# A change to a kernel

A Trainium2 kernel in raw Bass. Each change is traced through the code before it is run; then its result is given, and at the end why.

## The inputs

From the reference program:

~~~python
kernel_name = 'mk_adj_preln_d4_adj_r2_2b6bec'
~~~

The reference program's inputs, by name, type and shape:

~~~text
x: float32 [8192, 128]
adj: int32 [8192, 8192]
L0_gnn_W: float32 [128, 128]
L0_gnn_a: float32 [256, 1]
L1_gnn_W: float32 [128, 128]
L1_gnn_a: float32 [256, 1]
L2_gnn_W: float32 [128, 128]
L2_gnn_a: float32 [256, 1]
L3_gnn_W: float32 [128, 128]
L3_gnn_a: float32 [256, 1]
~~~

## The kernel

This version passes the check below. Parts that the changes do not touch are left out, as marked.

~~~python
from contextlib import ExitStack
import numpy as np
import concourse.bass as bass
from concourse import mybir
P = 128
F = 128
N = 8192
BLOCKS = 4
W = P * BLOCKS
GROUPS = N // W
LAST = GROUPS - 1
KT = N // P
CHUNKS = 4
JC = KT // CHUNKS
WORDS = W // 16
# ... lines 16 to 19 left out
PT = 8
PIECES = KT // PT * BLOCKS
QP = PIECES // CHUNKS
ADJ_RING = 4
BIN_RING = 8
# ... lines 25 to 30 stand in the diff
ALPHA = 0.2
EPS = 1e-5
THR = 1e-4
LIFT = 2.0 ** 64
STEEP = 4.0
# ... lines 36 to 40 left out
ONE_SWEEP = (1, 2)
EARLY = KT - 2 * BLOCKS
# ... lines 43 to 45 left out
F16 = mybir.dt.float16
U16 = mybir.dt.uint16
U8 = mybir.dt.uint8
I32 = mybir.dt.int32
ALU = mybir.AluOpType
# ... lines 51 to 56 stand in the diff
        self.tiles = slice(0, EARLY) if early else slice(0, KT)
        self.rows = slice(0, BLOCKS) if early else slice(0, KT)
        self.maximum = n + 1 if layer < 3 else n + 3
WHOLE = {0: Start(0, 0), 3: Start(5, 3)}
SOON = {1: Start(1, 1, True), 2: Start(3, 2, True)}
LATE = {1: Start(2, 1), 2: Start(4, 2)}
class Rows:
    def __init__(self, layer, value, unit=False, into=None):
        self.layer, self.value, self.unit = layer, value, unit
        self.blocks = 1 if unit else BLOCKS
        self.parity = 0 if unit else value % 2
        self.half = value if unit else value // 2
        self.tiles = bass.ds(value, 1) if unit else slice(value * BLOCKS, (value + 1) * BLOCKS)
        self.into = bass.ds(into, 1) if unit and into is not None else self.tiles
        self.to = REPROJECT if unit else layer + 1
        self.swept = None if unit else layer * GROUPS + value
        self.two = not unit and value == 0 and layer in ONE_SWEEP
        self.final = not unit and value == LAST and layer == LAYERS - 1
        self.by_dma = not unit and layer < 3 and value < LAST
# ... lines 76 to 81 stand in the diff
    def at(self, base):
        self.base, self.n = base, 0
    def did(self, ins):
        self.n += 1
        ins.then_inc(self.sem, 1)
# ... lines 87 to 91 left out
def need(eng, sem, n):
    if n > 0:
        eng.wait_ge(sem, n)
def every_group(layer, body, tail):
    groups = [Rows(layer, v) for v in range(GROUPS)]
    before = Rows(layer - 1, LAST) if layer in ONE_SWEEP else None
    for v, g in enumerate(groups):
        body(g, groups[v - 1] if v else before)
    if layer + 1 not in ONE_SWEEP:
        tail(groups[-1])
def values_made(layer, tile, again=False):
    base = {0: 0, 1: KT, 2: 2 * KT + EARLY, 3: 3 * KT + 2 * EARLY}[layer]
    return (base + (KT if again else 0) + tile) // SUB + 1
def ahead(v, c):
    return (v, c + LEAD) if c + LEAD < CHUNKS else (v + 1, c + LEAD - CHUNKS)
def build(nc, x, adj, ws, avs, out):
# ... lines 108 to 118 left out
    adj_pieces = adj.rearrange("(g h p o) (k c) -> g k h o p c", h=2, p=P, o=2, c=PT * P)
    degree_rows = nc.dram_tensor("degree_rows", (N,), F32).ap()
    with ExitStack() as ctx:
# ... lines 122 to 125 left out
        def sem(name):
            return ctx.enter_context(nc.semaphore(name))
        bits = sb("bits", [P, GROUPS, KT, WORDS], U16)
        vals = sb("vals", [P, KT, F + 2], F32)
        wh1 = sb("wh1", [P, KT + 1, F + 2], F32)
        mask = sb("mask", [P, 2, JC, W], U8)
        adj_int = sb("adj_int", [P, ADJ_RING, PT * P], I32)
        adj_pairs = sb("adj_pairs", [P, BIN_RING // 2, PT * P], F16)
# ... lines 134 to 147 left out
        packer = sb("packer", [P, BLOCKS, WORDS], F16)
# ... lines 149 to 151 left out
        S = sb("S", [P, 1], F32)
# ... lines 153 to 157 left out
        R = sb("R", [P, KT], F32)
# ... lines 159 to 164 left out
        degree_parts = sb("degree_parts", [P, KT, KT // PT], F32)
# ... lines 166 to 180 left out
        nm = sb("nm", [P, BLOCKS], F32)
        acc = [ps(f"acc{k}", [P, 2, 512]) for k in range(2)]
        ps_bc = ps("ps_bc", [P, 512])
        ps_wh = ps("ps_wh", [P, 2, 512])
        ps_pack = ps("ps_pack", [P, 512])
# ... lines 186 to 191 stand in the diff
        wh = wh1[:, 0:KT, 0:F]
        wh_and_spare = wh1[:, :, 0:F]
        ps_tr = ps_wh[:, 0, :]
        ps_s = ps_wh[:, 1, :]
        ps_mean = ps_wh[:, 1, 2 * P:2 * P + F]
        projected = ps_wh[:, :, 0:2 * (F + 2)].rearrange("p a (b f) -> p a b f", b=2)
        mask_words = flat(mask).bitcast(U16).rearrange("p (a b k w) -> p a b k w", a=2, b=JC, k=PLANES)
        adj_bytes = flat(adj_pairs).bitcast(U8).rearrange("p (r c o) -> p r c o", c=PT * P, o=2)
        after_layer_0 = flat(adj_pairs).bitcast(F32)
# ... lines 201 to 208 left out
        late_sums = [ps_pack[:, b * (F + 2):(b + 1) * (F + 2)] for b in range(3)] + [ps_bc[:, 0:F + 2]]
        ps_row_late = ps_tr
        h_halves = flat(h).bitcast(U16).rearrange("p (b f o) -> p b f o", b=BLOCKS, o=2)
        hT_halves = flat(hT).bitcast(U16).rearrange("p (b f o) -> p b f o", b=BLOCKS, o=2)
        halves, turned = flat(hT).bitcast(U16), flat(h).bitcast(U16)
        summed_up = h
        vals_of_trip = after_layer_0[:, 1024:1024 + TRIP * (F + 1)].rearrange("p (t f) -> p t f", t=TRIP)
        validb_of_trip = flat(adj_pairs).bitcast(BF16)[:, 2 * 1600:2 * 1600 + TRIP]
        mask_of_unit = flat(adj_int).bitcast(BF16)[:, 0:TRIP * P].rearrange("p (t i) -> p t i", i=P)
        q_of_unit = flat(q)[:, 0:TRIP * P].rearrange("p (n i) -> p n i", i=P)
        kept_of_unit = flat(q).bitcast(U8)[:, 8 * TRIP * P:9 * TRIP * P].rearrange("p (t i) -> p t i", i=P)
        nothing = packer[:, :, :].rearrange("p b w -> p (b w)")
# ... lines 221 to 233 left out
        wT_done = sem("wT_done")
        wT_copied = sem("wT_copied")
        wa_done = sem("wa_done")
        wa_copied = sem("wa_copied")
        adj_in = [sem(f"adj_in{k}") for k in range(ADJ_RING)]
# ... lines 239 to 244 stand in the diff
        smax_ready = sem("smax_ready")
        S_ready = sem("S_ready")
        numbered = sem("numbered")
        h_mean_ready = sem("h_mean_ready")
        mean_done = sem("mean_done")
# ... lines 250 to 282 left out
        x_in_0 = [sem(f"x_in_0_{c}") for c in range(CHUNKS)]
# ... lines 284 to 330 left out
        block = ctx.enter_context(nc.Block())
        @block.sync
        def _(sp):
            def load_x(c):
                t = slice(c * JC, (c + 1) * JC)
# ... lines 336 to 351 stand in the diff
                sp.dma_start(xin[:, :, :], by_group(sources[k])[v]).then_inc(x_in[k][v % 2], 16)
            def store(g):
                sp.wait_ge(x_new[g.layer], g.value + 1)
                sp.dma_start(by_group(targets[g.layer])[g.value], xnew[:, :, :]).then_inc(x_out[g.layer][g.parity], 16)
            def load_next_rows(g):
                sp.wait_ge(x_out[g.layer][g.parity], g.half * 16 + 16)
                load_rows(g.layer, g.value + 1)
            def turn_halves(g):
                n = g.layer * LAST + g.value + 1
                sp.wait_ge(halves_ready, 2 * n)
                sp.dma_start_transpose(turned.rearrange("p (n r) -> p n r", r=P), halves[:, :]).then_inc(turned_in, 16)
            def store_r(k):
                sp.wait_ge(rT_copied, k + 1)
                sp.dma_start(rows[k], r_rows).then_inc(rows_out, 16)
                sp.wait_ge(rows_out, 16 * (k + 1))
# ... lines 367 to 387 stand in the diff
            def turn_degrees():
                sp.wait_ge(degree_ready, 1)
                sp.dma_start(degree_rows.rearrange("(h p o) -> p h o", p=P, o=2),
                             degree[:, :].rearrange("p (h o) -> p h o", o=2)).then_inc(degree_out, 16)
                sp.wait_ge(degree_out, 16)
                sp.dma_start(degree[:, :], degree_rows.rearrange("(t p) -> p t", p=P), allow_slow_non_contiguous=True)\
                    .then_inc(degree_in, 16)
            def transfers(g, before):
                if g.layer == 1 and g.value == 4:
                    turn_degrees()
                if g.two:
                    store(before)
                    all_stored(before.layer)
# ... lines 401 to 403 left out
                if g.value < LAST:
                    load_row(g.layer, g.value + 1)
                if g.layer == 2 and g.value == 0:
                    sp.wait_ge(wh_ready[2], GROUPS)
                    sp.dma_start(whole(wh2), wh).then_inc(redo_stored, 16)
                if g.value > 0:
                    store(before)
                    load_next_rows(before)
                    if before.by_dma:
                        turn_halves(before)
            def store_halves(g):
                for a in range(2):
                    m = slice(2 * a, 2 * a + 2)
                    sp.wait_ge(half_new, a + 1)
                    sp.dma_start(by_group(targets[g.layer])[g.value][:, m, :], xnew[:, m, :]).then_inc(half_out, 16)
            for k in range(LAYERS):
# ... lines 420 to 423 left out
                if last:
                    sp.wait_ge(x_out[k][0], 16 * (GROUPS // 2))
                    sp.wait_ge(x_out[k][1], 16 * (GROUPS // 2 - 1))
                    sp.wait_ge(half_out, 2 * 16)
                elif k + 1 not in ONE_SWEEP:
                    all_stored(k)
                if k == 2:
                    sp.wait_ge(redo_known, 1)
                    units = sp.value_load(redo_counts[0:1, 0:1], min_val=1, max_val=KT)
                    spare = sp.value_load(redo_counts[0:1, 2:3], min_val=0, max_val=KT)
                    with sp.Fori(0, units) as u:
                        sp.wait_ge(redo_stored, u * 16 + 16)
                        sp.dma_start(xin[:, 0, :], by_tile(xs)[u]).then_inc(unit_x_in, 16)
                        sp.dma_start(wh_rows[:, :], by_tile(wh2)[u]).then_inc(unit_wh_in, 16)
                        sp.wait_ge(unit_x_new, u + 1)
                        sp.dma_start(by_tile(x3)[(u + spare) % (KT + 1)], xnew[:, 0, :]).then_inc(redo_stored, 16)
                    sp.wait_ge(redo_stored, units * 16 + 16)
        @block.gpsimd
        def _(pool):
# ... lines 443 to 446 left out
            nc.gpsimd.memset(packer[:, :, :], 0.0).then_inc(consts_ready, 1)
# ... lines 448 to 452 left out
            for h in range(2):
                for m in range(4):
                    nc.gpsimd.affine_select(out=packer[:, h, :], in_=packer[:, h, :], compare_op=ALU.not_equal,
                                            fill=float(2 ** (4 * h + m)), base=-WORDS * m,
                                            pattern=[[-1, WORDS]], channel_multiplier=1).then_inc(consts_ready, 1)
# ... lines 458 to 466 left out
            for n, to in enumerate([scales(st)[0][:, :] for st in starts] + [found[:, 0:1], found[:, 1:2], S[:, :]]):
                pool.wait_ge(smax_ready, n + 1)
                nc.gpsimd.partition_all_reduce(to, smax[:, :], P, RMAX).then_inc(S_ready, 1)
                if n == LATE[1].n:
                    for t in range(KT):
                        nc.gpsimd.memset(number[:, t:t + 1], float(t + 1)).then_inc(numbered, 1)
                    pool.wait_ge(adj_packed, GROUPS * PIECES)
                    nc.gpsimd.memset(packer[:, :, :], 0.0).then_inc(nothing_ready, 1)
        @block.vector
        def _(dve):
# ... lines 477 to 481 left out
            def variance(st, g, n):
# ... lines 483 to 492 left out
                else:
                    nc.vector.tensor_scalar(ve[:, m], ve[:, m], 1.0 / F, EPS, ALU.mult, ALU.add)\
                        .then_inc(var_ready[g.to], 1)
            def normal_scales(st, g, n):
                m = slice(0, g.blocks)
                if n == 0:
                    dve.wait_ge(sd_ready[g.to], g.value + 1)
# ... lines 500 to 510 left out
                else:
                    nc.vector.scalar_tensor_tensor(nm[:, m], mean2[:, m], -0.5, rs[:, m], ALU.mult, ALU.mult)\
                        .then_inc(norm_ready[g.to], 1)
# ... lines 514 to 587 left out
            def start_of_layer(st):
                if st.layer == 0:
                    unpack(Rows(st.layer, 0), 0)
# ... lines 591 to 593 left out
                if st.layer == 3:
                    unpack(Rows(st.layer, 0), 0)
# ... lines 596 to 614 left out
            def planes(words, buf):
                for b in range(PLANES):
                    op, amount = (ALU.logical_shift_left, 6 - b) if b <= 6 else (ALU.logical_shift_right, 1)
                    last = nc.vector.tensor_scalar(mask_words[:, buf, :, b, :], words, amount, ONES, op,
                                                   ALU.bitwise_and)
# ... lines 620 to 626 stand in the diff
                for j in range(JC):
                    t = c * JC + j
                    row, R_ = rrow[:, g.parity, :], R
                    if g.two:
                        st = SOON[g.layer] if t < EARLY else LATE[g.layer]
                        row, R_ = (row, R_early) if t < EARLY else (rrow_late, R)
# ... lines 633 to 641 left out
                    need(dve, q_used, g.swept * KT + t + 1 - RING)
                    nc.vector.scalar_tensor_tensor(q[:, j % RING, :], row, column(R_, t), mask[:, c % 2, j, :],
# ... lines 644 to 647 left out
            def both_parts(to, g, c):
                steps(nc.vector.tensor_tensor(by_halves(to), acc[g.parity][:, :, c:2 * (F + 2):F + 2],
                                              by_halves(factor[:, :]), ALU.mult))
                steps.did(nc.vector.tensor_tensor(to[:, 0:3], to[:, 0:3], ps_pack[:, c:3 * (F + 2):F + 2], ALU.add))
                steps.did(nc.vector.tensor_tensor(to[:, 3:4], to[:, 3:4], ps_bc[:, c:c + 1], ALU.add))
# ... lines 653 to 709 left out
            def new_rows(g, n):
                if n == 0:
                    dve.wait_ge(x_in[g.layer][g.parity], g.half * 16 + 16)
# ... lines 713 to 717 left out
                elif n == 0:
                    dve.wait_ge(elu_neg, g.swept - GROUPS + 1)
                    steps.did(nc.vector.scalar_tensor_tensor(o[:, :, :], o[:, :, :], 0.0, xin[:, :, :],
                                                             ALU.max, ALU.add))
                else:
                    dve.wait_ge(elu_exp, g.swept - GROUPS + 1)
# ... lines 724 to 875 left out
            def sweep(g, before):
                if g.value > 0:
                    loads = GROUPS // 2 - 1 + g.parity
                    dve.wait_ge(row_in[g.parity], (g.half + (g.parity + loads * g.layer)) * 16)
# ... lines 880 to 898 left out
            def last_halves(g):
# ... lines 900 to 919 left out
                dve.wait_ge(x_in[g.layer][g.parity], g.half * 16 + 16)
# ... lines 921 to 936 left out
            for k in range(LAYERS):
# ... lines 938 to 940 left out
                if k == 2:
# ... lines 942 to 944 left out
                    with dve.Fori(0, units) as value:
                        u = Rows(2, value, unit=True)
# ... lines 947 to 955 left out
        def _(pe):
# ... lines 957 to 960 left out
            last.then_inc(wT_done, 1)
            pe.wait_ge(wT_copied, 1)
            for k in range(LAYERS):
                last = nc.tensor.matmul(ps_s[:, 2 * k:2 * k + 2], wT[:, k, :], a_sb[:, k, :], start=True, stop=True)
# ... lines 965 to 981 stand in the diff
                if i == JC // BLOCKS - 1:
                    pe.wait_ge(norm_by_pool, c + 1)
                else:
                    pe.wait_ge(norm_ready[0], c * (JC // BLOCKS - 1) + i + 1)
                need(pe, hT_ready[0], v - 1)
# ... lines 987 to 990 left out
            def first_project(v):
                pe.wait_ge(hT_ready[0], v + 1)
                need(pe, wh_ready[0], v - 1)
# ... lines 994 to 998 left out
            for v in range(GROUPS):
                if v + 1 < GROUPS:
                    first_transposes(v + 1)
                first_project(v)
                if v == QP:
                    pack(0, 0)
# ... lines 1005 to 1008 left out
            def spread(columns, to):
                for b in range(columns.shape[1]):
                    last = nc.tensor.matmul(to[:, b * P:(b + 1) * P], columns[:, b:b + 1].broadcast_to([P, P]),
                                            ident[:, :], start=True, stop=True)
                return last
            def turn_r(k, to):
                nc.tensor.transpose(to[0:KT, 0:P], r[:, :], ident[:, :]).then_inc(rT_done, 1)
# ... lines 1016 to 1021 left out
            def last_tiles(g):
                for a in range(2):
                    for t in range(KT - RING, KT):
                        if a == 0:
                            pe.wait_ge(q_ready, g.swept * KT + (t + 1))
                        for b in (2 * a, 2 * a + 1):
                            to, _ = sums(g, t, b)
                            last = nc.tensor.matmul(to, q[:, t % RING, b * P:(b + 1) * P], vals[:, t, 0:width(g.layer)],
                                                    start=False, stop=(t == KT - 1), skip_group_check=True)
                    last.then_inc(half_summed, 1)
            def chunk(g, c, between):
                for j in range(JC):
                    t = c * JC + j
# ... lines 1035 to 1042 left out
                    pe.wait_ge(q_ready, g.swept * KT + (t + 1))
                    for b in range(BLOCKS):
                        to, first = sums(g, t, b)
                        last = nc.tensor.matmul(to, q[:, j % RING, b * P:(b + 1) * P], vals[:, t, 0:width(g.layer)],
                                                start=first, stop=(t == KT - 1 or g.two and t == EARLY - 1), skip_group_check=True)
# ... lines 1048 to 1055 stand in the diff
                for b in range(g.blocks):
                    last = nc.tensor.transpose(ps_tr[:, b * P:(b + 1) * P], h[:, b, :], ident[:, :])
                last.then_inc(tr_done[g.to], 1)
            def project(g):
                pe.wait_ge(hT_ready[g.to], g.value + 1)
# ... lines 1061 to 1063 left out
                last.then_inc(wh_done[g.to], 1)
            def sweep(g, before):
                need(pe, acc_free, g.swept - 1)
                def between(t):
                    if before and before.layer < 3:
                        if t == (36 if g.two else 52) and not before.by_dma:
                            transposes(before)
                        if t == (39 if g.two else 57):
                            project(before)
                    if g.value == 0 and not g.two and t == 7:
                        pe.wait_ge(row_ready, WHOLE[g.layer].n + 1)
                        turn_r(g.layer, ps_bc)
                    if g.last and t == 23:
                        pe.wait_ge(r_ready, SOON[g.layer + 1].n + 1)
                        spread(r_early[:, :], ps_bc).then_inc(row_done, 1)
# ... lines 1079 to 1086 left out
                for c in range(CHUNKS):
# ... lines 1088 to 1092 left out
            def trip_of_unit(u, i):
                p = u.value * TRIPS + i
                pe.wait_ge(unit_mask_ready, p + 1)
                for t in range(TRIP):
                    nc.tensor.matmul(counts_of_unit, mask_of_unit[:, t, :], validb_of_trip[:, t:t + 1],
                                     start=False, stop=False, skip_group_check=True)
                for t in range(TRIP):
                    pe.wait_ge(unit_q_ready, p * TRIP + (t + 1))
                    last = nc.tensor.matmul(acc[0][:, 0, 0:F + 1], q_of_unit[:, t, :], vals_of_trip[:, t, :],
                                            start=False, stop=False, skip_group_check=True)
                last.then_inc(unit_q_used, 1)
            for k in range(LAYERS):
                if k in WHOLE:
                    mean_row(k)
                    pe.wait_ge(r_ready, WHOLE[k].n + 1)
                    spread(r[:, 0:BLOCKS], ps_bc).then_inc(row_done, 1)
                every_group(k, sweep, last_tail)
                if k == 2:
                    pe.wait_ge(acc_free, 3 * GROUPS)
# ... lines 1112 to 1115 left out
                    with pe.Fori(0, units) as value:
                        u = Rows(2, value, unit=True)
                        nc.tensor.matmul(acc[0][:, 0, 0:P], nothing, nothing, start=True, stop=False,
                                         skip_group_check=True)
                        pe.wait_ge(unit_columns, value + 1)
                        spread(columns_2[:, :], ps_bc).then_inc(unit_row_done, 1)
                        with pe.Fori(0, trips) as i:
                            trip_of_unit(u, i)
                        nc.tensor.matmul(acc[0][:, 0, 0:P], nothing, nothing, start=False, stop=True,
                                         skip_group_check=True).then_inc(unit_swept, 1)
                        transposes(u)
                        project(u)
# ... lines 1128 to 1142 stand in the diff
            def first_deviations(c):
                t = slice(c * JC, (c + 1) * JC)
                act.wait_ge(var_ready[0], c + 1)
                nc.scalar.activation(sd_0[:, t], ve_0[:, t], ACT.Sqrt).then_inc(sd_ready[0], 1)
            def first_hT(v):
                act.wait_ge(tr_done[0], v + 1)
                need(act, wh_done[0], v - 1)
                nc.scalar.activation(hT_0[v % 2][:, :, :], turned_0[v % 2][:, :].rearrange("p (b f) -> p b f", b=BLOCKS),
                                     ACT.Relu, accum_out=h_sum[:, v:v + 1]).then_inc(hT_ready[0], 1)
            def first_wh(v):
                act.wait_ge(wh_done[0], v + 1)
                t = slice(v * BLOCKS, (v + 1) * BLOCKS)
                nc.scalar.activation(wh[:, t, :].rearrange("p (a b) f -> p a b f", a=2),
                                     projected_0[v % 2][:, :, :, 0:F], ACT.Copy)
                nc.scalar.activation(s[:, :, t].rearrange("p c (a b) -> p a b c", a=2),
                                     projected_0[v % 2][:, :, :, F:F + 2], ACT.Copy).then_inc(wh_ready[0], 1)
# ... lines 1159 to 1164 left out
            nc.scalar.activation(wT[:, :, :], ps_tr[:, :].rearrange("p (k f) -> p k f", k=LAYERS), ACT.Copy)\
                .then_inc(wT_copied, 1)
            act.wait_ge(wa_done, 1)
            nc.scalar.activation(w_sb[:, :, F:F + 2], ps_s[:, 0:8].rearrange("p (k c) -> p k c", k=LAYERS), ACT.Copy)\
                .then_inc(wa_copied, 1)
            first_deviations(1)
            act.wait_ge(consts_ready, CONSTS)
            for v in range(GROUPS):
                first_hT(v)
                if v > 0:
                    first_wh(v - 1)
# ... lines 1176 to 1184 stand in the diff
                t = st.tiles
                act.wait_ge(shift_ready, 3 * st.n + 1)
                nc.scalar.activation(r_[:, :], t2[:, st.rows], ACT.Exp, scale=ALPHA - 1.0).then_inc(r_ready, 1)
                act.wait_ge(shift_ready, 3 * st.n + 2)
                nc.scalar.activation(D_[:, t], s[:, 1, t], ACT.Exp, scale=ALPHA, bias=shift_[:, 1:2]).then_inc(D_ready, 1)
                act.wait_ge(shift_ready, 3 * st.n + 3)
                nc.scalar.activation(R_[:, t], s[:, 1, t], ACT.Exp, scale=1.0 - ALPHA, bias=shift_[:, 0:1])\
# ... lines 1192 to 1195 left out
            def copy_row(st, to, ps_row):
                act.wait_ge(row_done, st.n + 1)
                nc.scalar.activation(to, ps_row[:, :], ACT.Copy).then_inc(row_ready, 1)
            def copy_turned_r(k, ps_r):
                act.wait_ge(rT_done, k + 1)
                nc.scalar.activation(r_rows, ps_r[0:KT, 0:P], ACT.Copy).then_inc(rT_copied, 1)
            def weights_of_columns(n, tiles):
                act.wait_ge(floored, n)
                nc.scalar.activation(wh1[:, tiles, F + 1], s2_floored[:, tiles], ACT.Exp, scale=-STEEP)\
# ... lines 1205 to 1208 left out
            def values(st, t0, t1, used_by):
                act.wait_ge(D_lifted, st.n + 1)
                for t in range(t0, t1):
                    act.wait_ge(q_used, used_by.swept * KT + t + 1)
                    n = width(st.layer)
                    last = nc.scalar.activation(vals[:, t, 0:n], wh1[:, t, 0:n], ACT.Copy,
                                                scale=scales(st)[4][:, t:t + 1])
                    if t % SUB == SUB - 1:
                        last.then_inc(vals_ready, 1)
            def scaled_sums(g):
                act.wait_ge(x_in[g.layer][g.parity], g.half * 16 + 16)
                act.wait_ge(scales_ready, g.swept + 1)
                by = early4 if g.two else rec4
                for b in range(BLOCKS):
                    at = (b % 2) * (F + 2)
                    last = nc.scalar.activation(o[:, b, :], acc[g.parity][:, b // 2, at:at + F], ACT.Copy,
                                                scale=by[:, b:b + 1])
                last.then_inc(acc_free, 1)
            def elu(g):
                n = g.swept - GROUPS + 1
                act.wait_ge(elu_arg, n)
                nc.scalar.activation(e[:, :, :], o[:, :, :], ACT.Relu, scale=-1.0).then_inc(elu_neg, 1)
                act.wait_ge(elu_neg, n)
                nc.scalar.activation(e[:, :, :], e[:, :, :], ACT.Exp, scale=-1.0).then_inc(elu_exp, 1)
            def deviations(g):
                m = slice(0, g.blocks)
                act.wait_ge(var_ready[g.to], g.value + 1)
                nc.scalar.activation(sd[:, m], ve[:, m], ACT.Sqrt).then_inc(sd_ready[g.to], 1)
            def normalised(g):
                act.wait_ge(norm_ready[g.to], g.value + 1)
                for b in range(g.blocks):
                    last = nc.scalar.activation(h[:, b, :], xnew[:, b, :], ACT.Relu, bias=nm[:, b:b + 1],
                                                scale=rs[:, b:b + 1])
                last.then_inc(h_ready[g.to], 1)
                if g.by_dma:
                    act.wait_ge(h_ready[g.to], g.value + 1)
                    for i in range(2):
                        nc.scalar.activation(halves[:, i * W:(i + 1) * W].rearrange("p (b f) -> p b f", b=BLOCKS),
                                             h_halves[:, :, :, i], ACT.Copy).then_inc(halves_ready, 1)
            def join_halves(g):
                n = g.layer * LAST + g.value + 1
                act.wait_ge(turned_in, 16 * n)
                for i in range(2):
                    last = nc.scalar.activation(hT_halves[:, :, :, i],
                                                turned[:, i * W:(i + 1) * W].rearrange("p (b r) -> p b r", b=BLOCKS),
                                                ACT.Copy)
                last.then_inc(hT_ready[g.to], 1)
                if g.layer == 1:
                    return
                act.wait_ge(hT_ready[g.to], g.value + 1)
                if g.layer == 0:
                    last = nc.scalar.activation(summed_up[:, :, :], hT[:, :, :], ACT.Copy,
                                                accum_out=h_sum[:, g.value:g.value + 1])
                else:
                    for b in range(BLOCKS):
                        last = nc.scalar.activation(summed_up[:, b, :], hT[:, b, :], ACT.Copy, accum_out=h_sum[:, g.tile(b)])
                last.then_inc(h_summed, 1)
                act.wait_ge(h_summed, g.layer // 2 * LAST + g.value + 1)
            def copy_hT(g):
                if g.by_dma:
                    join_halves(g)
                    return
                act.wait_ge(tr_done[g.to], g.value + 1 if g.unit else 1)
                if g.layer < 2:
                    nc.scalar.activation(hT[:, :, :], ps_tr[:, :].rearrange("p (b f) -> p b f", b=BLOCKS), ACT.Copy,
                                         accum_out=h_sum[:, g.value:g.value + 1]).then_inc(hT_ready[g.to], 1)
                    return
                for b in range(g.blocks):
                    last = nc.scalar.activation(hT[:, b, :], ps_tr[:, b * P:(b + 1) * P], ACT.Copy,
                                                accum_out=h_sum[:, g.tile(b)])
                last.then_inc(hT_ready[g.to], 1)
            def copy_wh(g):
                act.wait_ge(wh_done[g.to], g.value + 1)
                if g.layer == 2 and not g.unit and g.value == 0:
                    act.wait_ge(redo_stored, 16)
                if g.unit:
                    nc.scalar.activation(wh_and_spare[:, g.into, :], projected[:, 0, 0:1, 0:F], ACT.Copy)
                    nc.scalar.activation(s[:, :, g.into].rearrange("p c b -> p b c"), projected[:, 0, 0:1, F:F + 2],
                                         ACT.Copy).then_inc(wh_ready[g.to], 1)
                    return
                nc.scalar.activation(wh[:, g.tiles, :].rearrange("p (a b) f -> p a b f", a=2),
                                     projected[:, :, :, 0:F], ACT.Copy)
# ... lines 1291 to 1304 stand in the diff
                    outputs_of(before, due)
                if g.value == 0 and not g.two:
                    due.append((6, lambda: copy_turned_r(g.layer, ps_bc)))
                if g.last:
                    st = SOON[g.layer + 1]
                    due.append((6, lambda: exponentials(st)))
                    if st.layer == 2:
                        due.append((6, lambda: weights_of_columns(1, slice(0, EARLY))))
                    due.append((QP + 5, lambda: copy_row(st, rrow[:, 0, :], ps_bc)))
                    for i, t0, t1 in ((2 * QP, 0, 24), (2 * QP + 3, 24, 36), (3 * QP + 4, 36, 52), (4 * QP, 52, EARLY)):
                        due.append((i, lambda t0=t0, t1=t1: values(st, t0, t1, g)))
                if g.two:
                    st = LATE[g.layer]
                    behind = Rows(g.layer - 1, LAST)
                    due.append((4 * QP, lambda: exponentials(st)))
                    due.append((4 * QP, lambda: factors(g.layer)))
                    if st.layer == 2:
                        due.append((4 * QP, lambda: weights_of_columns(2, slice(EARLY, KT))))
                    due.append((4 * QP, lambda: values(st, EARLY, KT, behind)))
                    due.append((4 * QP, lambda: copy_row(st, rrow_late, ps_row_late)))
                    due.append((4 * QP, lambda: copy_turned_r(g.layer, ps_tr)))
                    due.append((4 * QP, lambda: values(st, 0, EARLY, g)))
                due.sort(key=lambda d: d[0])
# ... lines 1328 to 1344 stand in the diff
                act.wait_ge(x_in[g.layer][g.parity], g.half * 16 + 16)
                for a in range(2):
                    m = slice(2 * a, 2 * a + 2)
                    act.wait_ge(half_scale, a + 1)
                    for b in (2 * a, 2 * a + 1):
                        at = (b % 2) * (F + 2)
                        last = nc.scalar.activation(o[:, b, :], acc[g.parity][:, a, at:at + F], ACT.Copy,
                                                    scale=rec4[:, b:b + 1])
                    last.then_inc(half_scaled, 1)
                    act.wait_ge(half_arg, a + 1)
                    nc.scalar.activation(e[:, m, :], o[:, m, :], ACT.Relu, scale=-1.0).then_inc(half_neg, 1)
                    act.wait_ge(half_neg, a + 1)
                    nc.scalar.activation(e[:, m, :], e[:, m, :], ACT.Exp, scale=-1.0).then_inc(half_exp, 1)
            def last_tail(g):
# ... lines 1359 to 1363 left out
                scaled_sums(g)
# ... lines 1365 to 1370 left out
                if g.layer == 2:
                    act.wait_ge(tau_ready, 1)
                    nc.scalar.activation(w_tau[:, :], s2_floored[:, :], ACT.Exp, scale=-STEEP).then_inc(w_tau_ready, 1)
                if g.layer < 3:
                    deviations(g)
                    normalised(g)
                    copy_hT(g)
                    copy_wh(g)
                if g.layer == 2:
                    table_of_exp(2)
            def rows_of_unit(u):
                act.wait_ge(unit_row_done, u.value + 1)
                nc.scalar.activation(rrow[:, 0, 0:2 * P], ps_bc[:, 0:2 * P], ACT.Copy).then_inc(unit_row_ready, 1)
            def trip_of_unit(u, i):
                p = u.value * TRIPS + i
                nc.scalar.activation(vals_of_trip[:, :, :], vals[:, bass.ds(i * TRIP, TRIP), 0:F + 1], ACT.Copy)
                act.wait_ge(unit_unpacked, p + 1)
                block_of_unit = u.value % BLOCKS
                nc.scalar.activation(mask_of_unit[:, :, :], mask[:, 0, 0:TRIP, bass.ds(block_of_unit * P, P)], ACT.Copy)\
                    .then_inc(unit_mask_ready, 1)
                act.wait_ge(unit_q_used, p + 1)
            def outputs_of_unit(u):
# ... lines 1393 to 1397 left out
                nc.scalar.activation(e[:, 0, :], o[:, 0, :], ACT.Relu, scale=-1.0).then_inc(unit_elu_neg, 1)
                act.wait_ge(unit_elu_neg, u.value + 1)
                nc.scalar.activation(e[:, 0, :], e[:, 0, :], ACT.Exp, scale=-1.0).then_inc(unit_elu_exp, 1)
# ... lines 1401 to 1438 left out
~~~

## The check

Each version is built for the chip and then run in the instruction-level simulator with its race detector on. The run must end, and the outputs must be finite and agree with the reference within bounds. A version can fail by a data race, a semaphore race, a deadlock, NaN or inf, wrong values, a read of memory that it has not written, or a refusal by the build. The simulator fills memory that was never written with NaN and refuses most reads of bytes that still belong to an earlier tile. The race detector takes semaphore waits and drains, with what follows from them, as order. Queue order serves between TensorE's matmuls and transposes, except in the row-tile case below; on another engine it does not order a compute instruction's write after an earlier compute instruction's read, whatever the distance. It also counts as data races, when nothing orders them, two engines on one PSUM bank and 32-partition quadrant, reads included; two matmuls from different row tiles of one tiling mode into one bank and quadrant; and two Pool instructions in which different Q7 cores both read or both write the same 16 partitions, the cores being counted from each operand's start partition. A wait on an engine's compute instruction covers its earlier compute instructions. Most reads of SBUF or PSUM bytes last written under another tensor's name are refused, padding included.

## Change 1, to the kernel above

~~~diff
--- before.py
+++ after.py
@@ -25,6 +25,12 @@
 LEAD = 2
 BEGUN = 12
 FIRST_PACKS = {4: (0, 1), 20: (0, 2), 35: (0, 3), 49: (1, 0), 63: (1, 1)}
+FROM_4, TO_14 = 120, 456
+RUN = 2 * QP
+RUNS_AT = (26, 60)
+STREAM = [LEAD * QP, 48, 80] + [PIECES * g + 24 for g in range(3, LAST - 1)] + [464, 496, 512]
+SIGNS_AND_OUTPUTS = {1: (7, 18, 21, 27, 32), 2: (9, 22, 26, 32, 40), "run": (5, 16, 19, 26, 32), "one": (7, 18, 21, 27, 30)}
+TRANSFERS = {1: (12, 22, 25, 27), 2: (14, 26, 30, 32), "run": (12, 17, 23, 25), "one": (12, 22, 25, 27)}
 PLANES = 8
 ONES = 0x4040
 MASK_VALUE = 64.0
@@ -51,6 +57,10 @@
 ACT = mybir.ActivationFunctionType
 AX = mybir.AxisListType
 RMAX = bass.bass_isa.ReduceOp.max
+def single_at(C):
+    if C <= FROM_4 // QP:
+        return 64 + (C - 6) * 14 + 13
+    return (C - 1) * JC - 1
 class Start:
     def __init__(self, n, layer, early=False):
         self.n, self.layer, self.early = n, layer, early
@@ -76,6 +86,27 @@
         self.last = not unit and value == LAST and layer + 1 in ONE_SWEEP
     def tile(self, b):
         return self.into if self.unit else slice(self.value * BLOCKS + b, self.value * BLOCKS + b + 1)
+def in_run(G):
+    return FROM_4 <= G < TO_14
+def kind(g):
+    return g.value if g.value in (1, 2) else "run" if FROM_4 <= STREAM[g.value] < TO_14 else "one"
+def pieces_of(g):
+    return range(STREAM[g.value], STREAM[g.value + 1])
+def buffer_of_pair(G):
+    pair = G // 2
+    return (pair - FROM_4 // 2) % BIN_RING if in_run(G) else pair % (BIN_RING // 2)
+def freed_by(G):
+    pair, ring = G // 2, BIN_RING // 2
+    if in_run(G):
+        first = pair - FROM_4 // 2 < BIN_RING
+        if first and buffer_of_pair(G) >= ring:
+            return 0
+        before = pair - ring if first else pair - BIN_RING
+    else:
+        before = pair - BIN_RING if 0 <= G - TO_14 < 2 * ring else pair - ring
+    return 2 * (before + 1)
+def singles_before(C):
+    return C if C * QP < FROM_4 else C - (TO_14 - FROM_4) // QP
 class Steps:
     def __init__(self, eng, sem):
         self.eng, self.sem, self.base, self.n = eng, sem, 0, 0
@@ -186,6 +217,12 @@
         def flat(t):
             names = "abc"[:len(t.shape) - 1]
             return t[tuple(slice(None) for _ in t.shape)].rearrange(f"p {' '.join(names)} -> p ({' '.join(names)})")
+        spare_pairs = bits[:, GROUPS - 2:GROUPS, :, :].rearrange("p v t w -> p (v t w)").bitcast(F16)\
+            .rearrange("p (r c) -> p r c", c=PT * P)
+        spare_bytes = bits[:, GROUPS - 2:GROUPS, :, :].rearrange("p v t w -> p (v t w)").bitcast(U8)\
+            .rearrange("p (r c o) -> p r c o", c=PT * P, o=2)
+        words_of_run = spare_pairs[:, 3, :].bitcast(U16)
+        all_words = bits[:, :, :, :].rearrange("p v t w -> p (v t w)")
         o, h, wT = xnew, e, hT
         r_rows = e[0:KT, 0, :]
         R_early, D_early = tau, recs
@@ -239,6 +276,8 @@
         adj_binary = sem("adj_binary")
         adj_packed = sem("adj_packed")
         bits_ready = sem("bits_ready")
+        words_copied = sem("words_copied")
+        words_turned = sem("words_turned")
         degree_ready = sem("degree_ready")
         degree_out = sem("degree_out")
         degree_in = sem("degree_in")
@@ -336,16 +375,17 @@
                 sp.dma_start(x_rows_0[:, t, :], whole(x)[:, t, :]).then_inc(x_in_0[c], 16)
             load_x(0)
             load_x(1)
-            def load_piece(v, n):
-                need(sp, adj_binary, v * PIECES + n + 1 - ADJ_RING)
+            def load_piece(G):
+                v, n = G // PIECES, G % PIECES
+                need(sp, adj_binary, G + 1 - ADJ_RING)
                 sp.dma_start(adj_int[:, n % ADJ_RING, :], adj_pieces[v, n // BLOCKS, n % BLOCKS // 2, n % 2])\
                     .then_inc(adj_in[n % ADJ_RING], 16)
             for i in range(ADJ_RING):
-                load_piece(0, i)
+                load_piece(i)
             load_x(2)
             load_x(3)
             for i in range(ADJ_RING, LEAD * QP):
-                load_piece(0, i)
+                load_piece(i)
             sources = [x, xs, xs, x3[0:N, :]]
             targets = [xs, xs, x3[0:N, :], out]
             def load_rows(k, v):
@@ -367,21 +407,30 @@
             def load_row(k, v):
                 need(sp, q_ready, (k * GROUPS + v - 1) * KT)
                 sp.dma_start(rrow[:, v % 2, :], rows_by_group[k, v].partition_broadcast(P)).then_inc(row_in[v % 2], 16)
+            def turn_words(G):
+                n = (G - FROM_4) // RUN + 1
+                sp.wait_ge(words_copied, 2 * n)
+                sp.dma_start_transpose(all_words[:, G // QP * JC * WORDS:(G // QP + 2) * JC * WORDS]
+                                       .rearrange("p (n r) -> p n r", r=P), words_of_run).then_inc(words_turned, 16)
             def transfers_and_pieces(g, before):
-                for i in range(PIECES):
-                    if g.value < LAST and i == 12:
+                row, stored, turned_, rows_ = TRANSFERS[kind(g)]
+                pieces = pieces_of(g)
+                for i in range(max(PIECES, len(pieces))):
+                    if g.value < LAST and i == row:
                         if before is None:
                             store_r(0)
                         load_row(0, g.value + 1)
-                    if before and i == 22:
+                    if before and i == stored:
                         store(before)
-                    if before and i == 25:
+                    if before and i == turned_:
                         turn_halves(before)
-                    if before and i == 27:
+                    if before and i == rows_:
                         load_next_rows(before)
-                    v, c = ahead(g.value, i // QP)
-                    if v <= LAST:
-                        load_piece(v, c * QP + i % QP)
+                    if i < len(pieces):
+                        G = pieces[i]
+                        if in_run(G - RUN - ADJ_RING) and (G - FROM_4) % RUN == ADJ_RING:
+                            turn_words(G - RUN - ADJ_RING)
+                        load_piece(G)
             def all_stored(k):
                 for b in range(2):
                     sp.wait_ge(x_out[k][b], 16 * (GROUPS // 2))
@@ -620,7 +669,11 @@
                 return last
             def unpack(g, c):
                 if g.layer == 0:
-                    dve.wait_ge(bits_ready, g.value * CHUNKS + (c + 1))
+                    C = g.value * CHUNKS + c
+                    if in_run(C * QP):
+                        dve.wait_ge(words_turned, 16 * ((C * QP - FROM_4) // RUN + 1))
+                    else:
+                        dve.wait_ge(bits_ready, singles_before(C) + 1)
                 planes(bits[:, g.value, c * JC:(c + 1) * JC, :], c % 2).then_inc(mask_ready, 1)
             def chunk(g, c, between):
                 dve.wait_ge(mask_ready, g.swept * CHUNKS + (c + 1))
@@ -965,17 +1018,36 @@
             last.then_inc(wa_done, 1)
             pe.wait_ge(wa_copied, 1)
             def pack(v, c):
-                if v == 0 and c == 0:
+                C = v * CHUNKS + c
+                if C == 0:
                     pe.wait_ge(consts_ready, CONSTS)
-                need(pe, bits_ready, v * CHUNKS + c)
+                if C * QP >= TO_14:
+                    pe.wait_ge(words_copied, (TO_14 - FROM_4) // QP)
+                need(pe, bits_ready, singles_before(C))
                 for i in range(0, QP, 2):
-                    pe.wait_ge(adj_binary, v * PIECES + (c * QP + i + 2))
+                    G = C * QP + i
+                    pe.wait_ge(adj_binary, G + 2)
                     for t in range(PT):
                         at = (i // BLOCKS * PT + t) * WORDS
                         last = nc.tensor.matmul(ps_pack[:, at:at + WORDS],
-                                                adj_pairs[:, i % BIN_RING // 2, t * P:(t + 1) * P],
+                                                adj_pairs[:, buffer_of_pair(G), t * P:(t + 1) * P],
                                                 packer[:, i % BLOCKS // 2, :], start=(i == 0 and t == 0),
                                                 stop=(i == QP - 2), skip_group_check=True)
+                    last.then_inc(adj_packed, 2)
+            def pack_run(G0):
+                if G0 == FROM_4:
+                    pe.wait_ge(bits_ready, FROM_4 // QP)
+                need(pe, words_copied, (G0 - FROM_4) // QP)
+                pe.wait_ge(adj_binary, G0 + RUN)
+                for i in range(0, RUN, 2):
+                    r = buffer_of_pair(G0 + i)
+                    pairs = adj_pairs[:, r, :] if r < BIN_RING // 2 else spare_pairs[:, r - BIN_RING // 2, :]
+                    pairs = pairs.rearrange("p (k b c) -> p k b c", k=2, b=BLOCKS)
+                    to, half = (ps_pack, ps_bc)[i // QP], i % QP // BLOCKS
+                    for b in range(BLOCKS):
+                        last = nc.tensor.matmul(to[b * WORDS:(b + 1) * WORDS, half * 2 * P:(half + 1) * 2 * P],
+                                                packer[:, i % BLOCKS // 2, :], pairs[:, :, b, :],
+                                                start=(i % BLOCKS == 0), stop=(i % BLOCKS == 2), skip_group_check=True)
                     last.then_inc(adj_packed, 2)
             def first_transposes(v):
                 c, i = v // (JC // BLOCKS), v % (JC // BLOCKS)
@@ -1048,8 +1120,14 @@
                     last.then_inc(q_used, 1)
                     if g.layer == 0 and g.value == 0 and t in FIRST_PACKS:
                         pack(*FIRST_PACKS[t])
-                    if g.layer == 0 and g.value > 0 and j == JC - 1 and ahead(g.value, c)[0] <= LAST:
-                        pack(*ahead(g.value, c))
+                    if g.layer == 0 and g.value > 0:
+                        for C in range(5, CHUNKS * GROUPS):
+                            if not in_run(C * QP) and single_at(C) == g.value * KT + t and C > 5:
+                                pack(C // CHUNKS, C % CHUNKS)
+                        if t in RUNS_AT:
+                            G0 = (g.value * CHUNKS + (3, 5)[RUNS_AT.index(t)]) * QP
+                            if in_run(G0):
+                                pack_run(G0)
                     between(t)
             def transposes(g):
                 pe.wait_ge(h_ready[g.to], g.value + 1)
@@ -1128,15 +1206,27 @@
                         pe.wait_ge(wh_ready[REPROJECT], value + 1)
         @block.scalar
         def _(act):
-            def binary(v, n):
-                act.wait_ge(adj_in[n % ADJ_RING], (v * (PIECES // ADJ_RING) + n // ADJ_RING) * 16 + 16)
-                need(act, adj_packed, v * PIECES + n // 2 * 2 + 2 - BIN_RING)
-                nc.scalar.activation(adj_bytes[:, n % BIN_RING // 2, :, n % 2], adj_int[:, n % ADJ_RING, :], ACT.Sign,
+            def binary(G):
+                v, n, r = G // PIECES, G % PIECES, buffer_of_pair(G)
+                act.wait_ge(adj_in[n % ADJ_RING], G // ADJ_RING * 16 + 16)
+                need(act, adj_packed, freed_by(G))
+                to = adj_bytes[:, r, :, n % 2] if r < BIN_RING // 2 else spare_bytes[:, r - BIN_RING // 2, :, n % 2]
+                if r == BIN_RING - 1 and n % 2 == 0:
+                    need(act, words_turned, (G - FROM_4) // RUN * 16)
+                nc.scalar.activation(to, adj_int[:, n % ADJ_RING, :], ACT.Sign,
                                      bias=threshold[:, 0:1],
                                      accum_out=degree_parts[:, v * BLOCKS + n % BLOCKS, n // BLOCKS:n // BLOCKS + 1])\
                     .then_inc(adj_binary, 1)
-            def words(v, c):
-                act.wait_ge(adj_packed, v * PIECES + (c + 1) * QP)
+            def copy_words(G0):
+                act.wait_ge(adj_packed, G0 + RUN)
+                for a, ps_ in enumerate((ps_pack, ps_bc)):
+                    nc.scalar.activation(words_of_run[:, a * JC * WORDS:(a + 1) * JC * WORDS], ps_[:, :], ACT.Copy,
+                                         scale=2.0 ** 24).then_inc(words_copied, 1)
+            def words(C):
+                v, c = C // CHUNKS, C % CHUNKS
+                act.wait_ge(adj_packed, (C + 1) * QP)
+                if C * QP >= TO_14:
+                    act.wait_ge(words_turned, (TO_14 - FROM_4) // RUN * 16)
                 nc.scalar.activation(bits[:, v, c * JC:(c + 1) * JC, :],
                                      ps_pack[:, :].rearrange("p (t n) -> p t n", t=JC), ACT.Copy,
                                      scale=2.0 ** 24).then_inc(bits_ready, 1)
@@ -1176,9 +1266,9 @@
                 if v % BLOCKS == BLOCKS - 1 and v // BLOCKS + 2 < CHUNKS:
                     first_deviations(v // BLOCKS + 2)
                 if v < QP or v % 2 == 0:
-                    binary(0, v if v < QP else (v + QP) // 2)
+                    binary(v if v < QP else (v + QP) // 2)
                 if v == QP + 2:
-                    words(0, 0)
+                    words(0)
             first_wh(GROUPS - 1)
             def exponentials(st):
                 _, shift_, r_, R_, D_ = scales(st)
@@ -1291,14 +1381,16 @@
                 nc.scalar.activation(s[:, :, g.tiles].rearrange("p c (a b) -> p a b c", a=2),
                                      projected[:, :, :, F:F + 2], ACT.Copy).then_inc(wh_ready[g.to], 1)
             def outputs_of(g, due):
-                due.append((QP - 1, lambda: scaled_sums(g)))
+                by = kind(Rows(0, g.value + 1)) if g.layer == 0 and g.value < LAST else "one"
+                summed, deviated, normal, turned_back, projected_ = SIGNS_AND_OUTPUTS[by]
+                due.append((summed, lambda: scaled_sums(g)))
                 if g.layer > 0:
                     due.append((QP + 2, lambda: elu(g)))
                 if g.layer < 3:
-                    due.append((2 * QP + 2, lambda: deviations(g)))
-                    due.append((2 * QP + 5, lambda: normalised(g)))
-                    due.append((3 * QP + 3, lambda: copy_hT(g)))
-                    due.append((3 * QP + 6, lambda: copy_wh(g)))
+                    due.append((deviated, lambda: deviations(g)))
+                    due.append((normal, lambda: normalised(g)))
+                    due.append((turned_back, lambda: copy_hT(g)))
+                    due.append((projected_, lambda: copy_wh(g)))
             def sweep(g, before):
                 due = []
                 if before:
@@ -1328,17 +1420,19 @@
                 if g.layer == 0:
                     if g.value == 0:
                         for n in range(BEGUN, LEAD * QP):
-                            binary(0, n)
-                    for i in range(PIECES):
+                            binary(n)
+                    pieces = pieces_of(g)
+                    for i in range(max(PIECES, len(pieces))):
                         while due and due[0][0] <= i:
                             due.pop(0)[1]()
-                        if i % QP == 1:
-                            v, c = ahead(g.value, i // QP - 1) if i > 1 else (g.value, LEAD - 1)
-                            if v <= LAST:
-                                words(v, c)
-                        v, c = ahead(g.value, i // QP)
-                        if v <= LAST:
-                            binary(v, c * QP + i % QP)
+                        G = STREAM[g.value] + i
+                        if i < len(pieces) or g.value == LAST:
+                            if G % QP == 1 and G // QP <= CHUNKS * GROUPS and not in_run(G - QP):
+                                words(G // QP - 1)
+                            if in_run(G - RUN) and (G - FROM_4) % RUN == 0:
+                                copy_words(G - RUN)
+                        if i < len(pieces):
+                            binary(G)
                 for _, do in due:
                     do()
             def last_halves(g):
~~~

### Trace

1. Hunks in order.
 - Constants: FROM_4=120, TO_14=456, RUN=16, STREAM, two schedule tables.
 - `single_at`, `in_run`, `kind`, `buffer_of_pair`, `freed_by`, `singles_before`: piece, buffer and semaphore arithmetic.
 - Views of `bits` groups 14 and 15 serve as spare pair buffers, plus `words_of_run` and `all_words`.
 - Semaphores `words_copied` and `words_turned`.
 - SP: `load_piece(G)`, `turn_words`, moved transfers.
 - DVE: `unpack` waits by chunk kind.
 - PE: `pack` renumbered, `pack_run` into ps_pack and ps_bc, new placement.
 - ACT: `binary(G)`, `copy_words`, `words(C)`, moved outputs and the new piece loop.

2. Is each piece handled once? PIECES=32, QP=8, GROUPS=16. STREAM is 16, 48, 80, then 120, 152, ..., 440 at indices 3 to 13, then 464, 496, 512. The ranges are contiguous: 40 pieces in group 2, 24 in group 13, 16 in group 15. Prefetch gives 0..15; ACT does 0..11, then `range(BEGUN, LEAD * QP)` does 12..15. All 512 are covered.

3. Is each chunk packed once, in order? FIRST_PACKS gives C=0 (separately) to 5. `single_at(6)`=77 is group 1 t=13; C=9 is t=55; C=10 is 133, group 2 t=5; C=14 is 189, t=61. Runs start at (4g+3)*8 and (4g+5)*8: group 3 gives 120 and 136, group 13 gives 440, while its 456 is outside. That is 21 runs, chunks 15..56. C=57 lands at 895, group 13 t=63; C=63 at 991, group 15 t=31. Nothing is missing.

4. Are the ring waits right? Single pair 59 uses buffer 3 and waits 2*56. Pair 60 is buffer 0 and waits for pair 56, also buffer 0. Pairs 64..67 are buffers 4..7, first use, no wait. Pair 68 waits for 60. At 456, pair 228 is buffer 0 and waits for 220, where (220-60)%8=0. The special case lasts `2 * ring`=8 pieces, pairs 228..231; pair 232 waits for 228, same buffer. Each pair increments adj_packed by 2, so `2 * (before + 1)` is exact. The total stays 512 for Pool.

5. Does the spare memory collide with words? Two groups are 2*64*32=4096 U16, four buffers of 1024. Spare 0 is chunks 56 and 57, spare 3 is 62 and 63 and is also `words_of_run`. `copy_words` overwrites spare 3 only after adj_packed reaches G0+16, so PE has read buffer 7. The next sign into buffer 7 waits `(G - FROM_4) // RUN * 16`: at G=134 zero, at G=150 16, at G=454 320. The odd piece follows on the same engine after that wait. The last transpose, G0=440, writes chunks 55 and 56, hence half of spare 0; it waits for words_copied 42, which follows adj_packed 456, so pair 224 has been read. `words(57)` onwards waits for words_turned 336, so chunks 62 and 63 are not written under the DMA. All names are `bits`, so nothing is read under a foreign name.

6. Is words_turned raced? Two transposes in flight could share it. Run k+1's copy comes after ACT waited for 16(k+1) at buffer 7, and `turn_words` waits for that copy, so the previous DMA has completed. DVE waits 16*(k+1): C=15 and 16 wait 16, C=56 waits 336. All transposes issue from SP, one stream, which the Trainium skill's page on DMA permits.

7. Is the layout right? A pair has 1024 columns, viewed (k=2, b=4, c=128). Output [32, 256] sits at partitions 32b, columns half*256. Column block n = 4a+2*half+k, partition b*32+w. The transpose puts in[r, n*128+p] at out[p, n, r], offset n*128+b*32+w, i.e. tile 4n+b. The piece index is 2a+half and the tile in it 4k+b, total 4(4a+2half+k)+b. They agree. Stationary [128,32] and moving 256 columns give 32 partitions at 0/32/64/96, legal column tiles in one bank; K is 128 throughout, so no different row tiles.

8. Accumulation: `start=(i % BLOCKS == 0)`. For half 0, i=0 starts and i=2 adds; half 1 at i=4 clears the bits of the bank's quadrant, but half 0 is complete and its data stays. As the Trainium skill's PSUM page says, only bits are cleared. Each quadrant b has its own start. `pack(57)` starts with 128 columns, clearing all quadrants.

9. Bank conflicts: does anything else hold ps_bc? In layer 0, group 0's turned r is copied by ACT before bits_ready 15, which the first `pack_run` awaits; that also covers `words(14)` on ps_pack. Later runs wait words_copied 2k. C=57 waits 42, before group 15's spread at t=23. Closed by these waits.

10. bits_ready counts: before C=57, 57-42=15 words done (0..14). ACT issues words(14) at G=121, skips G=457 as G-8=449 is in the run, issues words(57) at 465 and words(63) at G=513 through the `g.value == LAST` arm; G=521 gives 65, refused. DVE waits 16 for C=57. Good.

11. Deadlock in a run group. PE t=26 needs signs up to i=15; of the outputs only scaled_sums (5) is before. ACT i=16 does deviations, then copy_words. SP's turn at i=20 needs load 19, hence sign 15, plus the store at 17 (x_new). DVE needs it for chunk 4g+3. So x_new and var_ready must precede that unpack; the DVE positions are left out. PE t=60 needs i=31, past copy_hT at 26, whose turn is SP index 23 after halves at ACT 19. SP load 22 needs sign 18, so it gets there. The second run's copy is at i=0 of the next group and its turn at i=4, before scaled_sums at 5. Buffer 7 at i=14 and i=30 waits for turns already issuable.

12. Deadlock in groups 1 and 2. C=6 at t=13 needs i=7, where scaled_sums also runs; q_used of t=13 is incremented before the pack, so DVE may run RING further. C=8 at t=41 needs normalised (21); C=12 at group 2 t=33 needs deviations (22); C=14 at t=61 needs i=39, after copy_hT at 32 but before copy_wh at 40, which comes after project at t=57. These are plausible but rest on unseen DVE positions.

13. Other operands: the fp32 PSUM read to U16 SBUF on ACT is the same form as `words`. The transpose is 2-byte, 128 partitions, destination at multiples of 2048 bytes. No SBUF is added. The [P,2,128] moving operand against a flat 256-column output is the one builder detail not shown.

14. Weighing: ring, layout, counts and banks all close. The riskiest access is spare 3 doubling as `words_of_run`, closed by `need(act, words_turned, (G - FROM_4) // RUN * 16)`. The remaining doubt is a cycle through hidden DVE positions, then a builder shape refusal. The forecast is that it passes.

Verdict before the run: it passes the check (chance of passing: 80 in 100).

### Result

The version passed the check. It also gave the right result on a Trainium2 chip.

## Why change 1 passed

A near version failed with a data race:

~~~text
RaceCondition: Single-core race (core 0)
WRITE(bits) without proper synchronization with prior op READ(bits) which is PE instruction #1535, but this WRITE is only synchronized with PE instructions through #1522.
Prior Instruction I-17355 :  PE Matmult out=[dt.float32@ps_bc_set+256:[[512, 32], [1, 256]]] in=[dt.float16@bits_set+31744:[[32768, 128], [512, 2], [1, 128]], dt.float16@packer_set+32:[[128, 128], [1, 32]]] start_tensor_calc=False stop_tensor_calc=True tile_size=(128, 32) tile_position=(0, 0) 
[cut]
~~~

From that version to this one:

~~~diff
--- before.py
+++ after.py
@@ -1219,6 +1219,6 @@
                     .then_inc(adj_binary, 1)
             def copy_words(G0):
+                act.wait_ge(adj_packed, G0 + RUN)
                 for a, ps_ in enumerate((ps_pack, ps_bc)):
-                    act.wait_ge(adj_packed, G0 + (a + 1) * QP)
                     nc.scalar.activation(words_of_run[:, a * JC * WORDS:(a + 1) * JC * WORDS], ps_[:, :], ACT.Copy,
                                          scale=2.0 ** 24).then_inc(words_copied, 1)
~~~

The tightest place is buffer 7. `words_of_run = spare_pairs[:, 3, :].bitcast(U16)` puts the words copied from PSUM over the last sign pair of the same run. `pack_run` reads that pair at i = 14, accumulating into ps_bc. In `copy_words`, `act.wait_ge(adj_packed, G0 + RUN)` holds both copies until all eight pairs have been read.

The near version waited `G0 + (a + 1) * QP` inside the loop. For a = 0 that is G0 + 8: ps_pack is finished, but PE may still be reading buffer 7 for ps_bc. The message names that read: `bits_set+31744` is 28672 + 3 * 1024, the start of spare buffer 3, with `packer_set+32` and `ps_bc_set+256`, which is i = 14, half 1, b = 0. The write was ordered only through PE #1522, while the read is #1535. The message does not print the writing instruction; the a = 0 copy is the likely one.

The rule comes from the message and the stated check: a write by another engine needs a semaphore wait that covers the earlier read. A finished source bank does not free a destination that another matmul still reads. In the other direction, `need(act, words_turned, (G - FROM_4) // RUN * 16)` keeps the next signs off words that the DMA is still reading.

The trace in hindsight. The forecast was right. Step 5 decided it: `copy_words` overwrites spare 3 only after adj_packed reaches G0+16, the wait that the near version weakened. Step 14 names the same overlap but credits the words_turned wait, which guards the other direction.

Step 13 is false: "destination at multiples of 2048 bytes". The destination starts at C * 512 two-byte words, C = 15, 17, ..., 55, so at 15,360 bytes, then every 2,048: odd multiples of 1,024, still 32-byte aligned.

Steps 11 and 12 rested on left-out DVE positions. The pass settles their deadlock doubts, and step 13's doubt about the [P, 2, 128] moving operand.

To carry over. When a change places an output buffer over an input buffer of the same batch, check that the first write waits for the last read of that input, and not merely for the PSUM bank being copied to be complete.
